# A change to a kernel

A Trainium2 kernel in raw Bass. Each change is traced through the code before it is run; then its result is given, and at the end why.

## The inputs

From the reference program:

~~~python
kernel_name = 'mk_conv_seq_d1_conv_nchw384_r4_a9dfc2'
~~~

The reference program's inputs, by name, type and shape:

~~~text
x: float32 [32, 96, 56, 56]
L0_conv_g1: float32 [96]
L0_conv_b1: float32 [96]
L0_conv_w_qkv: float32 [96, 288]
L0_conv_b_qkv: float32 [288]
L0_conv_w_proj: float32 [96, 96]
L0_conv_b_proj: float32 [96]
L0_conv_g2: float32 [96]
L0_conv_b2: float32 [96]
L0_conv_w_fc1: float32 [96, 192]
L0_conv_b_fc1: float32 [192]
L0_conv_w_fc2: float32 [192, 96]
L0_conv_b_fc2: float32 [96]
~~~

## The kernel

This version passes the check below. Parts that the changes do not touch are left out, as marked.

~~~python
from contextlib import ExitStack
import numpy as np
import concourse.bass as bass
import concourse.mybir as mybir
F32 = mybir.dt.float32
F16 = mybir.dt.float16
ALU = mybir.AluOpType
ACT = mybir.ActivationFunctionType
AX = mybir.AxisListType
C, SIDE, WS, SHIFT, NH = 96, 56, 7, 3, 12
HD = C // NH
L = WS * WS
BANDS = SIDE // WS
PAIRS = BANDS // 2
TURNS = 4
TOK = BANDS * L
PT = 2 * L
PART = TOK // 2
W1 = 64
PR = W1 + L
QUADS = NH // 4
HID = 2 * C
REST = HID - 128
HEAD = 3 * HD
MASK0, MAXROW = C, C + 4
QUAD = C // QUADS
CH = 4 * L
GROUP = PAIRS * CH
EPS = 1e-5
SCALE = HD ** -0.5
GAIN = 64.0
FULL = 128
FILL = 96
LOAD, ORDER, TURN, BACK, QK, KEYS, VALUES, SCORE, STACK, PROB, WEIGH = 9, 7, 6, 5, 4, 3, 2, 2, 2, 0, -1
AFTER = 8
BIAS = -4
HIDDEN, RESULT, STORE = (-5, -4), (-6, -5), (-7, -6)
N_CONST = 9 + 6 + 4 + 6
class Band:
    def __init__(self, i, c):
        self.i, self.c = i, c
    def count(self, per, add=0):
        return per * self.c + add if self.i is None else self.i * (TURNS * BANDS * per) + (per * self.c + add)
    def used(self, ring, per):
        fixed = (self.c // ring + 1) * per
        return fixed if self.i is None else self.i * (TURNS * BANDS // ring * per) + fixed
    def image(self):
        return self.c // BANDS if self.i is None else self.i * TURNS + self.c // BANDS
    def step(self, d):
        return Band(self.i, self.c + d)
    def last(self):
        return self.c % BANDS == BANDS - 1
def build(nc, x, g1, b1, wqkv, bqkv, wproj, bproj, g2, b2, wfc1, bfc1, wfc2, bfc2,
          ident_d, heads_d, rows_d, out):
    images = x.shape[0]
    NB = images * BANDS
    FIRST = 9
    rounds = (NB - FIRST - LOAD) // (TURNS * BANDS)
    ctx = ExitStack()
    with ctx:
        def sb(name, shape, dt=F32):
            return ctx.enter_context(nc.sbuf_tensor(name, shape, dt))
        def sem(name):
            return ctx.enter_context(nc.semaphore(name))
        ident = sb("ident", [128, 128])
        half = sb("half", [128, 2 * PAIRS])
        wraw, w1raw = sb("wraw", [C, 3 * C]), sb("w1raw", [C, HID])
        wide, wide1 = sb("wide", [FULL, 3 * C]), sb("wide1", [FULL, HID])
# ... lines 69 to 71 left out
        wp, w2 = sb("wp", [FULL, C]), sb("w2", [FULL, 3, C])
        vec = sb("vec", [C, 6])
        G1, B1, BP, G2, B2, BF = range(6)
        xr = sb("xr", [C, 4, WS, SIDE])
        xw = sb("xw", [C, 8, TOK])
        tok, xn = sb("tok", [PT, 2, 2, PAIRS, C]), sb("xn", [PT, 2, 2 * PAIRS, C])
        st, mv = sb("st", [PT, 2, 2 * PAIRS, 6]), sb("mv", [PT, 2, 2 * PAIRS, 2])
        ve, rs = sb("ve", [PT, 2, 2 * PAIRS]), sb("rs", [PT, 2, 2 * PAIRS])
        xfh, xfl = sb("xfh", [FULL, 4, 2, TOK], F16), sb("xfl", [FULL, 4, 2, TOK], F16)
        nat = sb("nat", [C, 4, 4, TOK], F16)
        kst = sb("kst", [FULL, 3, QUADS, TOK], F16)
        qbd = sb("qbd", [FULL, 2, NH, TOK], F16)
        kbd = sb("kbd", [FULL, 2, NH, TOK], F16)
        qst = sb("qst", [FULL, 3, QUADS, TOK], F16)
# ... lines 86 to 88 left out
        probs = sb("probs", [FULL, 2, QUADS, PAIRS, CH])
        rsum = sb("rsum", [PR, 2, 2 * NH])
        on = sb("on", [PR, 2, 2, C])
        oT = sb("oT", [FULL, TOK])
# ... lines 93 to 95 left out
        psum = ctx.enter_context(nc.psum_tensor("psum", [128, 8, 512], F32))
        A, B, D, O_BANK, V_BANK, O_HALF = 0, 2, 6, 4, 5, 256
        side = C * 3 * TOK
        stack_pages = nc.dram_tensor("stack_pages", [4, 2 * (side + 3 * TOK)], F16, kind="Internal").ap()
        q_stack = [stack_pages[n, 0:side].rearrange("(c m t) -> c m t", m=3, t=TOK) for n in range(4)]
        k_stack = [stack_pages[n, TOK + side:TOK + 2 * side].rearrange("(c m t) -> c m t", m=3, t=TOK) for n in range(4)]
        both_parts = [stack_pages[n, TOK:TOK + 2 * side].rearrange("(s c m t) -> c s m t", s=2, m=3, t=TOK)[:, :, 0:2, :] for n in range(4)]
        high_parts = [stack_pages[n].rearrange("(s r) -> s r", s=2)[:, 0:side].rearrange("s (c m t) -> c s m t", m=3, t=TOK)[:, :, 0, :] for n in range(4)]
        consts_in, filled, rows_one, vbd_zero, vbd_ones = sem("consts_in"), sem("filled"), sem("rows_one"), sem("vbd_zero"), sem("vbd_ones")
        psum_clear, weights_wide, weights_high, weights_set = sem("psum_clear"), sem("weights_wide"), sem("weights_high"), sem("weights_set")
        bias_made, bias_set = sem("bias_made"), sem("bias_set")
        x_in = [sem(f"x_in{n}") for n in range(8)]
        nat_out = [sem(f"nat_out{n}") for n in range(4)]
        high_out = [sem(f"high_out{n}") for n in range(4)]
        key_in = [sem(f"key_in{n}") for n in range(2)]
        stack_in = [sem(f"stack_in{n}") for n in range(4)]
        max_in = [sem(f"max_in{n}") for n in range(2)]
        y_out = [sem(f"y_out{n}") for n in range(8)]
        STACK_IN, KEY_IN = 5 * 16, 5 * 16
        X_IN = [16] * 7 + [2 * 16]
        passed = sem("passed")
        x_ordered, t_made, tokens_in = sem("x_ordered"), sem("t_made"), sem("tokens_in")
        bn_done, stats_done, eps_done, root_done, centred, normed = (sem(n) for n in ("bn_done", "stats_done", "eps_done", "root_done", "centred", "normed"))
        n_made, n_high, n_low = sem("n_made"), sem("n_high"), sem("n_low")
# ... lines 120 to 128 left out
        def steps(engine, step):
            for t in range(-LOAD, FIRST):
                step(Band(None, t))
            with engine.Fori(0, rounds) as i:
                for t in range(TURNS * BANDS):
                    step(Band(i, FIRST + t))
            for t in range(FIRST + TURNS * BANDS * rounds, NB - STORE[1]):
                step(Band(None, t))
        def has(b):
            return b.i is not None or 0 <= b.c < NB
        def turns(b):
            return b.i is not None or 0 <= b.c < NB + AFTER
        def wait(engine, s, value):
            if not isinstance(value, int) or value > 0:
                engine.wait_ge(s, value)
        def alone(engine):
            engine.sem_inc(passed, 1)
        def masked_slot(b):
            return 2 if b.last() else b.c % 2
        def odd(t):
            return t.c % 2 == 1
        def image_rows(b):
            r = (b.c % BANDS) * WS + SHIFT
            return [(0, r, WS - SHIFT), (WS - SHIFT, 0, SHIFT)] if b.last() else [(0, r, WS)]
        def three_parts(bank):
            return psum[:, bank:bank + 2, :].rearrange("p b (s r) -> p (b s) r", s=2)[:, 0:3, 0:PART]
        @block.sync
        def _(sp):
            def const(dst, src):
                sp.dma_start(dst, src).then_inc(consts_in, 16)
            def column(n, v):
                const(vec[:, n:n + 1], v.rearrange("(c a) -> c a", a=1))
            sp.wait_ge(filled, 1)
            const(ident[:, :], ident_d)
            const(wraw[:, :], wqkv)
            const(w1raw[:, :], wfc1)
            const(wp[0:C, :], wproj)
            const(w2[:, 0, :], wfc2[0:FULL, :])
            for m in range(2):
                const(w2[REST * m:REST * (m + 1), 1 + m, :], wfc2[FULL:HID, :])
            const(brow[C:C + 1, :], bqkv.rearrange("(a c) -> a c", a=1))
            const(brow1[C:C + 1, :], bfc1.rearrange("(a c) -> a c", a=1))
            for n, v in ((G1, g1), (B1, b1), (BP, bproj), (G2, g2), (B2, b2), (BF, bfc2)):
                column(n, v)
            for n in range(2):
                const(kbd[QUAD:QUAD + 4, n, :, :], rows_d[2, 0:4])
                const(qbd[MASK0:MAXROW, n, :, :], rows_d[2, 0:4])
            for n in range(3):
                const(qst[QUAD:QUAD + 4, n, :, :], rows_d[n // 2, 0:4, 0:QUADS, :])
                const(kst[MASK0:MAXROW + 1, n, :, :], rows_d[n // 2, :, 0:QUADS, :])
            sp.wait_ge(consts_in, 16 * N_CONST)
            def load_x(b):
                wait(sp, x_ordered, b.count(1, -3))
                alone(sp)
                for at, row, rows in image_rows(b):
                    sp.dma_start(xr[:, b.c % 4, at:at + rows, :], x[b.image(), :, row:row + rows, :]).then_inc(x_in[b.c % 8], 16)
            def key_blocks(b):
                n = b.c % 2
                wait(sp, s_made, b.count(QUADS, -QUADS))
                alone(sp)
                sp.wait_ge(high_out[b.c % 4], b.used(4, 16))
                alone(sp)
                sp.dma_start(qst[0:QUAD, masked_slot(b), :, :], q_stack[b.c % 4].rearrange("(c a) m t -> m a c t", c=QUADS)[0]).then_inc(key_in[n], 16)
                for h in range(4):
                    sp.dma_start(kbd[HD * h:HD * (h + 1), n, h:NH:4, :],
                                 k_stack[b.c % 4].rearrange("(c h d) m t -> h m d c t", c=QUADS, h=4)[h, 2]).then_inc(key_in[n], 16)
            def stacks(b):
                n = b.c % 4
                wait(sp, p_made, b.count(QUADS, -QUADS))
                alone(sp)
                sp.wait_ge(nat_out[n], b.used(4, 16))
                alone(sp)
                sp.dma_start(kst[0:C, masked_slot(b), :, :], k_stack[n].rearrange("(c a) m t -> (a m) c t", c=QUADS)).then_inc(stack_in[n], 16)
                for h in range(4):
                    sp.dma_start(qbd[HEAD * h:HEAD * (h + 1), b.c % 2, h:NH:4, :],
                                 q_stack[n].rearrange("(c h d) m t -> h (d m) c t", c=QUADS, h=4)[h]).then_inc(stack_in[n], 16)
            def maxima(b):
                n = b.c % 2
                sp.wait_ge(max_row, b.count(1, 1))
                alone(sp)
                sp.dma_start(qbd[MAXROW:MAXROW + 1, n, :, :], mrow[:, n, :]).then_inc(max_in[n], 16)
            def save_parts(b):
                n = b.c % 4
                wait(sp, stack_in[n], b.step(-4).used(4, STACK_IN))
                alone(sp)
                sp.wait_ge(qk_high, b.count(1, 1))
                alone(sp)
                sp.dma_start(high_parts[n], nat[:, n, 0:4:2, :]).then_inc(high_out[n], 16)
                sp.wait_ge(qk_low, b.count(1, 1))
                alone(sp)
                sp.dma_start(both_parts[n], nat[:, n, :, :].rearrange("c (s m) t -> c s m t", s=2)).then_inc(nat_out[n], 16)
            def store_y(b):
                sp.wait_ge(y_made, b.count(1, 1))
                alone(sp)
                for at, row, rows in image_rows(b):
                    sp.dma_start(out[b.image(), :, row:row + rows, :], yr[:, b.c % 2, at:at + rows, :]).then_inc(y_out[b.c % 8], 16)
            def step(t):
                for offset, stage in ((LOAD, load_x), (KEYS, key_blocks)):
                    if has(t.step(offset)):
                        stage(t.step(offset))
                if odd(t):
                    for offset in STORE:
                        if has(t.step(offset)):
                            store_y(t.step(offset))
                for offset, stage in ((STACK, stacks), (SCORE, maxima), (QK, save_parts)):
                    if has(t.step(offset)):
                        stage(t.step(offset))
# ... lines 236 to 239 left out
        def _(pool):
            nc.gpsimd.memset(half[:, :], -0.5)
            nc.gpsimd.memset(vbd[:, :, :, :, :], 0.0).then_inc(vbd_zero, 1)
            pool.wait_ge(vbd_zero, 1)
            nc.gpsimd.memset(vbd[0:L, :, :, 0, HD:HD + 1], GAIN)
            nc.gpsimd.memset(vbd[W1:PR, :, :, 1, HD:HD + 1], GAIN).then_inc(vbd_ones, 1)
            pool.wait_ge(vbd_ones, 1)
            pool.wait_ge(consts_in, 16 * N_CONST)
            def order_x(b):
                pool.wait_ge(x_in[b.c % 8], b.used(8, X_IN[b.c % 8]))
                alone(pool)
                wait(pool, f_made, b.count(1, -7))
                alone(pool)
                src, dst, inner = xr[:, b.c % 4, :, :], xw[:, b.c % 8, :], BANDS - 1
                nc.gpsimd.tensor_copy(dst[:, 0:inner * L].rearrange("c (w r s) -> c w r s", w=inner, r=WS),
                                      src[:, :, SHIFT:SHIFT + inner * WS].rearrange("c r (w s) -> c w r s", s=WS))
                end = dst[:, inner * L:TOK].rearrange("c (r s) -> c r s", r=WS)
                nc.gpsimd.tensor_copy(end[:, :, 0:WS - SHIFT], src[:, :, SIDE - WS + SHIFT:SIDE])
                nc.gpsimd.tensor_copy(end[:, :, WS - SHIFT:WS], src[:, :, 0:SHIFT]).then_inc(x_ordered, 1)
            def add_bias(b):
                pool.wait_ge(t_made, b.step(AFTER).count(1, 1))
                alone(pool)
                nc.gpsimd.tensor_scalar(f[:, b.c % 8, :], f[:, b.c % 8, :], vec[:, BF:BF + 1], None, ALU.add).then_inc(f_biased, 1)
            def normalise(b):
                n = b.c % 2
                wide_by_token = [PT, 2 * PAIRS, C]
                pool.wait_ge(stats_done, b.count(1, 1))
                alone(pool)
                nc.gpsimd.tensor_scalar(ve[:, n, :], mv[:, n, :, 1], EPS, None, ALU.add).then_inc(eps_done, 1)
                wait(pool, n_made, b.count(1, -1))
                alone(pool)
                nc.gpsimd.tensor_tensor(xn[:, n, :, :], tok[:, n, :, :, :].rearrange("t k p c -> t (k p) c"), mv[:, n, :, 0:1].to_broadcast(wide_by_token),
                                        ALU.subtract).then_inc(centred, 1)
                pool.wait_ge(eps_done, b.count(1, 1))
                alone(pool)
                nc.gpsimd.tensor_tensor(rs[:, n, :], ve[:, n, :], half[0:PT, :], ALU.pow).then_inc(root_done, 1)
                pool.wait_ge(root_done, b.count(1, 1))
                alone(pool)
                pool.wait_ge(centred, b.count(1, 1))
                alone(pool)
                nc.gpsimd.tensor_tensor(xn[:, n, :, :], xn[:, n, :, :], rs[:, n, :].rearrange("t (g a) -> t g a", a=1).to_broadcast(wide_by_token),
                                        ALU.mult).then_inc(normed, 1)
            def step(t):
                if turns(t.step(TURN)):
                    normalise(t.step(TURN))
                if has(t.step(ORDER)):
                    order_x(t.step(ORDER))
                if has(t.step(BIAS)):
                    add_bias(t.step(BIAS))
            steps(pool, step)
        @block.tensor
        def _(pe):
            pe.wait_ge(consts_in, 16 * N_CONST)
            pe.wait_ge(psum_clear, 1)
            pe.wait_ge(rows_one, 1)
            nc.tensor.matmul(psum[C:C + 1, 1, 0:3 * C], vec[:, B1:B1 + 1], wraw[:, :], start=True, stop=True)
            nc.tensor.matmul(psum[C:C + 1, 2, 0:HID], vec[:, B2:B2 + 1], w1raw[:, :], start=True, stop=True).then_inc(bias_made, 1)
            pe.wait_ge(weights_set, 1)
            pe.wait_ge(vbd_ones, 1)
            def three(dst, high, low, b, kind):
                for n, (weights, tokens) in enumerate(((high, xfh), (high, xfl), (low, xfh))):
                    last = nc.tensor.matmul(dst, weights, tokens[:, b.c % 4, kind, :], start=n == 0, stop=n == 2)
                return last
            def most_and_rest(bank, high, low, b, kind):
                products = ((high, xfh), (high, xfl), (low, xfh))
                for n, (weights, tokens) in enumerate(products):
                    nc.tensor.matmul(three_parts(bank)[:, 0:2, :], weights[:, 0:FULL], tokens[:, b.c % 4, kind, :].rearrange("c (s t) -> c s t", s=2),
                                     start=n == 0, stop=n == 2)
                for n, (weights, tokens) in enumerate(products):
                    for s in range(2):
                        last = nc.tensor.matmul(psum[REST * s:REST * (s + 1), bank + 1, 0:PART], weights[:, FULL:FULL + REST], tokens[:, b.c % 4, kind, s * PART:(s + 1) * PART],
                                                start=n == 0, stop=n == 2)
                return last
            def values(t):
                b = t.step(VALUES)
                if not has(b):
                    return
                pe.wait_ge(n_low, b.count(1, 1))
                if has(t.step(WEIGH - 1)):
                    pe.wait_ge(f_made, t.step(WEIGH - 1).count(1, 1))
# ... lines 320 to 327 left out
                last.then_inc(v_made, 1)
            def scores(t, u):
                b = t.step(SCORE)
                if not has(b):
                    return
                if u == 0:
                    pe.wait_ge(key_in[b.c % 2], b.used(2, KEY_IN))
                    if odd(t):
                        if has(t.step(QK - 1)):
                            pe.wait_ge(qk_low, t.step(QK - 1).count(1, 1))
                    elif has(t.step(HIDDEN[1] - 1)):
                        pe.wait_ge(gelu_done, t.step(HIDDEN[1] - 1).count(1, 1))
                wait(pe, s_maxed, b.count(QUADS, u))
                for p in range(PAIRS):
                    for w in range(2):
# ... lines 343 to 345 left out
                last.then_inc(s_made, 1)
            def shifted(t, u):
                b = t.step(PROB)
                if not has(b):
                    return
                if u == 0:
                    pe.wait_ge(stack_in[b.c % 4], b.used(4, STACK_IN))
                    pe.wait_ge(max_in[b.c % 2], b.used(2, 16))
                    pe.wait_ge(n_low, t.step(BACK - 1).count(1, 1))
                wait(pe, exp_done, b.count(QUADS, u))
                for p in range(PAIRS):
                    for w in range(2):
                        toks = slice((2 * p + w) * L, (2 * p + w + 1) * L)
                        last = nc.tensor.matmul(psum[W1 * w:W1 * w + L, B + p // 2, p % 2 * CH:(p % 2 + 1) * CH],
                                                kst[:, masked_slot(b), u, toks], qbd[:, b.c % 2, 4 * u:4 * u + 4, toks], start=True, stop=True)
                last.then_inc(p_made, 1)
            def weighted(t, d):
                b = t.step(WEIGH)
                if not has(b):
                    return
                if d == 0:
                    pe.wait_ge(v_in, b.count(2, 2))
                    pe.wait_ge(exp_done, b.count(QUADS, QUADS))
                    wait(pe, o_in, b.count(2))
                for h in range(NH):
                    for n in range(2):
                        p = 2 * d + n
                        dst = psum[W1 * n:W1 * n + L, O_BANK, O_HALF * d:O_HALF * d + 2 * NH * (HD + 1)].rearrange("t (w h e) -> t w h e", w=2, h=NH)
# ... lines 374 to 376 left out
            def turn(t):
# ... lines 378 to 385 left out
                if odd(t):
                    if has(t.step(STORE[1])):
                        pe.wait_ge(y_made, t.step(STORE[1]).count(1, 1))
                    else:
                        wait(pe, tokens_in, b.count(1))
                else:
                    wait(pe, tokens_in, b.count(1))
                    if has(t.step(QK - 1)):
                        pe.wait_ge(qk_low, t.step(QK - 1).count(1, 1))
# ... lines 395 to 400 left out
            def back(t):
# ... lines 402 to 404 left out
                pe.wait_ge(normed, b.count(1, 1))
                if odd(t):
                    wait(pe, gelu_done, t.step(HIDDEN[1]).count(1, 1)) if has(t.step(HIDDEN[1])) else None
                if has(t.step(PROB)):
                    pe.wait_ge(exp_done, t.step(PROB).count(QUADS, QUADS))
                wait(pe, n_low, b.count(1))
                for kind in range(2):
                    for p in range(PAIRS):
                        last = nc.tensor.transpose(psum[0:C, B + kind, p * PT:(p + 1) * PT], xn[:, b.c % 2, kind * PAIRS + p, :], ident[0:PT, 0:PT])
                last.then_inc(n_made, 1)
            def queries_keys(t):
                b = t.step(QK)
                if not has(b):
                    return
                at = D if odd(t) else A
                pe.wait_ge(n_low, b.count(1, 1))
                if odd(t):
                    pe.wait_ge(tokens_in, t.step(TURN).count(1, 1))
                elif has(t.step(SCORE)):
                    pe.wait_ge(s_maxed, t.step(SCORE).count(QUADS, QUADS))
                for m in range(2):
                    last = three(psum[0:C, at + m, 0:TOK], wh[:, m * C:(m + 1) * C], wl[:, m * C:(m + 1) * C], b, 0)
                last.then_inc(qk_made, 1)
            def max_transpose(t):
                b = t.step(SCORE)
                if not has(b):
                    return
                pe.wait_ge(s_maxed, b.count(QUADS, QUADS))
                pe.wait_ge(v_in, t.step(VALUES).count(2, 2))
                alone(pe)
                nc.tensor.transpose(psum[0:NH * PAIRS, V_BANK, 0:PR], nmax[:, b.c % 2, :], ident[0:PR, 0:PR]).then_inc(mt_made, 1)
            def out_transposes(t):
                b = t.step(WEIGH)
                if not has(b):
                    return
                pe.wait_ge(o_normed, b.count(1, 1))
                alone(pe)
                for d in range(2):
                    for w in range(2):
                        n = 2 * d + w
                        last = nc.tensor.transpose(psum[0:C, O_BANK, n * 2 * W1:n * 2 * W1 + PR], on[:, d, w, :], ident[0:PR, 0:PR])
                last.then_inc(ot_made, 1)
            def project(t):
                b = t.step(WEIGH)
                if not has(b):
                    return
                pe.wait_ge(o_in, b.count(2, 2))
                if has(t.step(SCORE)):
                    pe.wait_ge(max_row, t.step(SCORE).count(1, 1))
                nc.tensor.matmul(psum[0:C, V_BANK, 0:TOK], wp[:, :], oT[:, :], start=True, stop=True).then_inc(proj_made, 1)
            def expand(t, n):
                b = t.step(HIDDEN[n])
                if not has(b):
                    return
                if n == 0:
                    pe.wait_ge(n_low, b.step(1 + AFTER).count(1, 1))
                    if has(t.step(PROB)):
                        pe.wait_ge(exp_done, t.step(PROB).count(QUADS, QUADS))
                elif has(t.step(SCORE)):
                    pe.wait_ge(s_maxed, t.step(SCORE).count(QUADS, QUADS))
                last = most_and_rest((B, A)[n], w1h, w1l, b, 1)
                last.then_inc(fc1_made, 1)
# ... lines 467 to 481 left out
            def step(t):
                if odd(t):
                    shifted(t, 0)
                    values(t)
                    scores(t, 0)
                    weighted(t, 0)
                    shifted(t, 1)
                    scores(t, 1)
                    weighted(t, 1)
                    shifted(t, 2)
                    scores(t, 2)
                    turn(t)
                    expand(t, 0)
                    expand(t, 1)
                    max_transpose(t)
                    out_transposes(t)
                    back(t)
                    queries_keys(t)
                    project(t)
                else:
                    scores(t, 0)
                    weighted(t, 0)
                    shifted(t, 0)
                    values(t)
                    scores(t, 1)
                    shifted(t, 1)
                    weighted(t, 1)
                    shifted(t, 2)
                    scores(t, 2)
                    turn(t)
                    out_transposes(t)
                    back(t)
                    max_transpose(t)
                    queries_keys(t)
                    project(t)
                    contract(t, 0)
                    contract(t, 1)
            steps(pe, step)
        @block.scalar
        def _(act):
            act.wait_ge(weights_set, 1)
            act.wait_ge(vbd_ones, 1)
            def value_blocks(t):
                b = t.step(VALUES)
                act.wait_ge(v_made, b.count(1, 1))
                for w in range(2):
                    rows = slice(W1 * w, W1 * w + L)
                    nc.scalar.activation(vbd[rows, b.c % 4, :, w, 0:HD], psum[rows, V_BANK, 0:PAIRS * C].rearrange("t (h d) -> t h d", d=HD),
                                         ACT.Copy).then_inc(v_in, 1)
            def exps(t, u):
                b = t.step(PROB)
                act.wait_ge(p_made, b.count(QUADS, u + 1))
                nc.scalar.activation(probs[0:PR, b.c % 2, u, :, :].rearrange("j (g q) k -> j g (q k)", g=2), psum[0:PR, B:B + 2, 0:2 * CH],
                                     ACT.Exp).then_inc(exp_done, 1)
            def by_token(t):
                b = t.step(TURN)
                act.wait_ge(t_made, b.count(1, 1))
                wait(act, normed, b.count(1, -1))
                nc.scalar.activation(tok[:, b.c % 2, :, :, :].rearrange("t k p c -> t k (p c)"), psum[0:PT, D:D + 2, 0:PAIRS * C], ACT.Copy).then_inc(tokens_in, 1)
            def back_high(t):
                b = t.step(BACK)
                act.wait_ge(n_made, b.count(1, 1))
                nc.scalar.activation(xfh[0:C, b.c % 4, :, :], psum[0:C, B:B + 2, 0:TOK], ACT.Copy).then_inc(n_high, 1)
            def queries_keys_high(t):
                b = t.step(QK)
                at = D if odd(t) else A
                act.wait_ge(qk_made, b.count(1, 1))
                wait(act, nat_out[b.c % 4], b.step(-4).used(4, 16))
                wait(act, high_out[b.c % 4], b.step(-4).used(4, 16))
                nc.scalar.activation(nat[0:C, b.c % 4, 0:4:2, :], psum[0:C, at:at + 2, 0:TOK], ACT.Copy, scale=1 / GAIN).then_inc(qk_high, 1)
            def max_rows(t):
                b = t.step(SCORE)
                act.wait_ge(mt_made, b.count(1, 1))
                wait(act, max_in[b.c % 2], b.step(-2).used(2, 16))
                nc.scalar.activation(mrow[:, b.c % 2, :].rearrange("h (w t) -> h w t", w=2),
                                     psum[0:NH * PAIRS, V_BANK, 0:2 * W1].rearrange("h (w t) -> h w t", w=2)[:, :, 0:L],
                                     ACT.Copy).then_inc(max_row, 1)
            def out_by_channel(t):
                b = t.step(WEIGH)
                act.wait_ge(ot_made, b.count(1, 1))
                for d in range(2):
                    nc.scalar.activation(oT[0:C, d * 2 * PT:(d + 1) * 2 * PT].rearrange("c (p w t) -> c p w t", p=2, w=2),
                                         psum[0:C, O_BANK, d * 4 * W1:(d + 1) * 4 * W1].rearrange("c (w p t) -> c p w t", w=2, p=2)[:, :, :, 0:L],
                                         ACT.Copy).then_inc(o_in, 1)
            def gelu(t, n):
                b = t.step(HIDDEN[n])
                at = (B, A)[n]
                act.wait_ge(fc1_made, b.count(1, 1))
                nc.scalar.activation(hid[:, b.c % 2, :, :], three_parts(at), ACT.Gelu, scale=1 / GAIN).then_inc(gelu_done, 1)
            def step(t):
                def run(offset, stage, *more):
                    if has(t.step(offset)):
                        stage(t, *more)
                run(PROB, exps, 0)
                if odd(t):
                    run(VALUES, value_blocks)
                    run(PROB, exps, 1)
                    run(PROB, exps, 2)
                    run(HIDDEN[0], gelu, 0)
                    run(HIDDEN[1], gelu, 1)
                    run(WEIGH, out_by_channel)
                    run(SCORE, max_rows)
                    if turns(t.step(BACK)):
                        back_high(t)
                    run(QK, queries_keys_high)
                else:
                    run(PROB, exps, 1)
                    run(VALUES, value_blocks)
                    run(PROB, exps, 2)
                    if turns(t.step(TURN)):
                        by_token(t)
                    run(WEIGH, out_by_channel)
                    run(SCORE, max_rows)
                    run(QK, queries_keys_high)
                    if turns(t.step(BACK)):
                        back_high(t)
            steps(act, step)
        @block.vector
        def _(dve):
            for a in (kbd, qbd, qst):
                nc.vector.memset(a[:, :, :, :], 0.0)
            nc.vector.memset(w2[:, 1:3, :], 0.0)
            for a in (wide, wide1, wp, xfh, xfl, oT, kst, probs):
                last = nc.vector.memset(a[FILL:FULL], 0.0)
            last.then_inc(filled, 1)
            dve.wait_ge(filled, 1)
            nc.vector.memset(xfh[C:C + 1, :, :, :], 1.0).then_inc(rows_one, 1)
            nc.vector.memset(psum[:, :, :], 1.0).then_inc(psum_clear, 1)
            dve.wait_ge(consts_in, 16 * N_CONST)
            g = vec[:, G1:G1 + 1]
            nc.vector.tensor_scalar(wide[0:C, 0:C], wraw[:, 0:C], g, SCALE * GAIN, ALU.mult, ALU.mult)
            nc.vector.tensor_scalar(wide[0:C, C:3 * C], wraw[:, C:3 * C], g, GAIN, ALU.mult, ALU.mult)
            nc.vector.tensor_scalar(wide1[0:C, :], w1raw[:, :], vec[:, G2:G2 + 1], GAIN, ALU.mult, ALU.mult)
            dve.wait_ge(bias_made, 1)
            nc.vector.tensor_tensor(brow1[C:C + 1, :], psum[C:C + 1, 2, 0:HID], brow1[C:C + 1, :], ALU.add)
            nc.vector.tensor_tensor(brow[C:C + 1, :], psum[C:C + 1, 1, 0:3 * C], brow[C:C + 1, :], ALU.add).then_inc(bias_set, 1)
            dve.wait_ge(bias_set, 1)
            nc.vector.tensor_scalar(wide1[C:C + 1, :], brow1[C:C + 1, :], GAIN, None, ALU.mult)
            nc.vector.tensor_scalar(wide[C:C + 1, 0:C], brow[C:C + 1, 0:C], SCALE * GAIN, None, ALU.mult)
            nc.vector.tensor_scalar(wide[C:C + 1, C:3 * C], brow[C:C + 1, C:3 * C], GAIN, None, ALU.mult).then_inc(weights_wide, 1)
            dve.wait_ge(weights_wide, 1)
            nc.vector.tensor_copy(w1h[:, :], wide1[:, :])
            nc.vector.tensor_copy(wh[:, :], wide[:, :]).then_inc(weights_high, 1)
            dve.wait_ge(weights_high, 1)
            nc.vector.tensor_tensor(w1l[:, :], wide1[:, :], w1h[:, :], ALU.subtract)
            nc.vector.tensor_tensor(wl[:, :], wide[:, :], wh[:, :], ALU.subtract).then_inc(weights_set, 1)
            def maxima(t, u):
                b = t.step(SCORE)
                dve.wait_ge(s_made, b.count(QUADS, u + 1))
                dst = nmax[:, b.c % 2, 16 * u:16 * u + 16].rearrange("i (h g q) -> i g q h", h=4, g=2)
                nc.vector.tensor_reduce(dst, psum[0:PR, A:A + 2, 0:2 * CH].rearrange("i g (q h j) -> i g q h j", q=2, j=L),
                                        axis=AX.X, op=ALU.max, negate=True).then_inc(s_maxed, 1)
            def divide(t):
                b = t.step(WEIGH)
                dve.wait_ge(pv_made, b.count(2, 2))
                src = psum[0:PR, O_BANK, 0:2 * O_HALF].rearrange("t (d r) -> t d r", d=2)[:, :, 0:2 * NH * (HD + 1)].rearrange("t d (n e) -> t d n e", e=HD + 1)
                nc.vector.reciprocal(rsum[:, :, :].rearrange("t d (n e) -> t d n e", e=1), src[:, :, :, HD:HD + 1]).then_inc(o_inverted, 1)
                dve.wait_ge(o_inverted, b.count(1, 1))
                nc.vector.tensor_tensor(on[:, :, :, :].rearrange("t d w (h e) -> t d (w h) e", e=HD), src[:, :, :, 0:HD],
                                        rsum[:, :, :].rearrange("t d (n e) -> t d n e", e=1).to_broadcast([PR, 2, 2 * NH, HD]), ALU.mult).then_inc(o_normed, 1)
            def by_token(t):
                b = t.step(TURN)
                dve.wait_ge(t_made, b.count(1, 1))
                wait(dve, normed, b.count(1, -1))
                nc.vector.tensor_copy(tok[:, b.c % 2, :, :, :].rearrange("t k p c -> t k (p c)"), psum[0:PT, D:D + 2, 0:PAIRS * C]).then_inc(tokens_in, 1)
            def stats(t):
                b = t.step(TURN)
                n = b.c % 2
                wait(dve, centred, b.count(1, -1))
                dve.wait_ge(tokens_in, b.count(1, 1))
                for g in range(2 * PAIRS):
                    last = nc.vector.bn_stats(st[:, n, g, :], tok[:, n, g // PAIRS, g % PAIRS, :])
                last.then_inc(bn_done, 1)
                dve.wait_ge(bn_done, b.count(1, 1))
                alone(dve)
                for g in range(2 * PAIRS):
                    last = nc.vector.bn_aggr(mv[:, n, g, :], st[:, n, g, :])
                last.then_inc(stats_done, 1)
            def back_low(t):
                b = t.step(BACK)
                dve.wait_ge(n_high, b.count(1, 1))
                nc.vector.tensor_tensor(xfl[0:C, b.c % 4, :, :], psum[0:C, B:B + 2, 0:TOK], xfh[0:C, b.c % 4, :, :], ALU.subtract).then_inc(n_low, 1)
            def queries_keys_low(t):
                b = t.step(QK)
                at = D if odd(t) else A
                dve.wait_ge(qk_high, b.count(1, 1))
                parts = nat[0:C, b.c % 4, :, :]
                nc.vector.scalar_tensor_tensor(out=parts[:, 1:4:2, :], in0=psum[0:C, at:at + 2, 0:TOK], scalar=1 / GAIN, in1=parts[:, 0:4:2, :],
                                               op0=ALU.mult, op1=ALU.subtract).then_inc(qk_low, 1)
            def residual(t):
                b = t.step(WEIGH)
                dve.wait_ge(proj_made, b.count(1, 1))
                wait(dve, y_made, b.count(1, -7))
                nc.vector.scalar_tensor_tensor(out=f[:, b.c % 8, :], in0=psum[0:C, V_BANK, 0:TOK], scalar=vec[:, BP:BP + 1], in1=xw[:, b.c % 8, :],
                                               op0=ALU.add, op1=ALU.add).then_inc(f_made, 1)
            def result(t, n):
                b = t.step(STORE[n])
                dve.wait_ge(fc2_made, b.count(1, 1))
                dve.wait_ge(f_biased, b.count(1, 1))
                back = b.step(-2)
                wait(dve, y_out[back.c % 8], back.used(8, X_IN[back.c % 8])) if has(back) else None
                dst, src, res, inner = yr[:, b.c % 2, :, :], psum[0:C, D + n, 0:TOK], f[:, b.c % 8, :], BANDS - 1
                parts = [(dst[:, :, SHIFT:SHIFT + inner * WS].rearrange("c r (w s) -> c w r s", s=WS),
# ... lines 685 to 691 left out
            def step(t):
                def run(at, offset, stage, *more):
                    if has(at.step(offset)):
                        stage(at, *more)
                before = t.step(-1)
                run(before, WEIGH, residual)
                if odd(t):
                    if turns(before.step(BACK)):
                        back_low(before)
                    run(before, QK, queries_keys_low)
                    run(t, STORE[0], result, 0)
                    run(t, SCORE, maxima, 0)
                    run(t, STORE[1], result, 1)
                    run(t, SCORE, maxima, 1)
                else:
                    run(t, SCORE, maxima, 0)
                    run(before, QK, queries_keys_low)
                    run(t, SCORE, maxima, 1)
                run(t, WEIGH, divide)
                run(t, SCORE, maxima, 2)
                if turns(t.step(TURN)):
                    if odd(t):
                        by_token(t)
                    stats(t)
                if odd(t) and turns(t.step(BACK)):
                    back_low(t)
            steps(dve, step)
def constants():
    ident = np.eye(128, dtype=np.float32)
    heads = np.ones((1, 1), np.float32)
    rows = np.zeros((3, 5, NH, TOK), np.float16)
    for w in range(BANDS):
        for r in range(WS):
            for s in range(WS):
                lower, right = r >= WS - SHIFT, w == BANDS - 1 and s >= WS - SHIFT
                t = w * L + r * WS + s
                rows[2, 2 * lower + right, :, t] = 1
                for region in range(4):
                    rows[0, region, :, t] = 0 if region % 2 == right else -100
                    rows[1, region, :, t] = 0 if region == 2 * lower + right else -100
    rows[0:2, 4] = 1
    return ident, heads, rows
_INS = ["x"] + ["L0_conv_" + n for n in ("g1", "b1", "w_qkv", "b_qkv", "w_proj", "b_proj", "g2", "b2", "w_fc1", "b_fc1", "w_fc2", "b_fc2")]
def kernel(**inputs):
# ... lines 736 to 741 left out
    for name, a in given.items():
        arrays[f"in_{name}_dram"] = a
        args.append(nc.dram_tensor(f"in_{name}_dram", a.shape, mybir.dt.from_np(a.dtype), kind="ExternalInput").ap())
    args.append(nc.dram_tensor("out_0_dram", given["x"].shape, F32, kind="ExternalOutput").ap())
# ... lines 746 to 749 left out
~~~

## The check

Each version is built for the chip and then run in the instruction-level simulator with its race detector on. The run must end, and the outputs must be finite and agree with the reference within bounds. A version can fail by a data race, a semaphore race, a deadlock, NaN or inf, wrong values, a read of memory that it has not written, or a refusal by the build. The simulator fills memory that was never written with NaN and refuses most reads of bytes that still belong to an earlier tile.

## Change 1, to the kernel above

~~~diff
--- before.py
+++ after.py
@@ -35,7 +35,7 @@
 AFTER = 8
 BIAS = -4
 HIDDEN, RESULT, STORE = (-5, -4), (-6, -5), (-7, -6)
-N_CONST = 9 + 6 + 4 + 6
+N_CONST = 8 + 6
 class Band:
     def __init__(self, i, c):
         self.i, self.c = i, c
@@ -102,6 +102,8 @@
         both_parts = [stack_pages[n, TOK:TOK + 2 * side].rearrange("(s c m t) -> c s m t", s=2, m=3, t=TOK)[:, :, 0:2, :] for n in range(4)]
         high_parts = [stack_pages[n].rearrange("(s r) -> s r", s=2)[:, 0:side].rearrange("s (c m t) -> c s m t", m=3, t=TOK)[:, :, 0, :] for n in range(4)]
         consts_in, filled, rows_one, vbd_zero, vbd_ones = sem("consts_in"), sem("filled"), sem("rows_one"), sem("vbd_zero"), sem("vbd_ones")
+        probs_zero = sem("probs_zero")
+        keys_zero, key_masks, stacks_zero, stack_masks = sem("keys_zero"), sem("key_masks"), sem("stacks_zero"), sem("stack_masks")
         psum_clear, weights_wide, weights_high, weights_set = sem("psum_clear"), sem("weights_wide"), sem("weights_high"), sem("weights_set")
         bias_made, bias_set = sem("bias_made"), sem("bias_set")
         x_in = [sem(f"x_in{n}") for n in range(8)]
@@ -145,6 +147,10 @@
             engine.sem_inc(passed, 1)
         def masked_slot(b):
             return 2 if b.last() else b.c % 2
+        def first(t, step):
+            return t.i is None and t.c == step
+        def kinds(b):
+            return 2 if has(b.step(-AFTER)) else 1
         def odd(t):
             return t.c % 2 == 1
         def image_rows(b):
@@ -158,8 +164,8 @@
                 sp.dma_start(dst, src).then_inc(consts_in, 16)
             def column(n, v):
                 const(vec[:, n:n + 1], v.rearrange("(c a) -> c a", a=1))
-            sp.wait_ge(filled, 1)
             const(ident[:, :], ident_d)
+            sp.dma_start(xr[:, 0, :, :], x[0, :, SHIFT:SHIFT + WS, :]).then_inc(x_in[0], 16)
             const(wraw[:, :], wqkv)
             const(w1raw[:, :], wfc1)
             const(wp[0:C, :], wproj)
@@ -170,14 +176,23 @@
             const(brow1[C:C + 1, :], bfc1.rearrange("(a c) -> a c", a=1))
             for n, v in ((G1, g1), (B1, b1), (BP, bproj), (G2, g2), (B2, b2), (BF, bfc2)):
                 column(n, v)
-            for n in range(2):
-                const(kbd[QUAD:QUAD + 4, n, :, :], rows_d[2, 0:4])
-                const(qbd[MASK0:MAXROW, n, :, :], rows_d[2, 0:4])
-            for n in range(3):
-                const(qst[QUAD:QUAD + 4, n, :, :], rows_d[n // 2, 0:4, 0:QUADS, :])
-                const(kst[MASK0:MAXROW + 1, n, :, :], rows_d[n // 2, :, 0:QUADS, :])
-            sp.wait_ge(consts_in, 16 * N_CONST)
+            sp.wait_ge(filled, 1)
+            sp.dma_start(xfh[C:C + 1, :, :, :].rearrange("a n k t -> a (n k) t"), rows_d[0, 4:5, 0:8, :]).then_inc(rows_one, 16)
+            def key_mask_rows():
+                sp.wait_ge(keys_zero, 1)
+                for n in range(2):
+                    sp.dma_start(kbd[QUAD:QUAD + 4, n, :, :], rows_d[2, 0:4]).then_inc(key_masks, 16)
+                for n in range(3):
+                    sp.dma_start(qst[QUAD:QUAD + 4, n, :, :], rows_d[n // 2, 0:4, 0:QUADS, :]).then_inc(key_masks, 16)
+            def stack_mask_rows():
+                sp.wait_ge(stacks_zero, 1)
+                for n in range(2):
+                    sp.dma_start(qbd[MASK0:MAXROW, n, :, :], rows_d[2, 0:4]).then_inc(stack_masks, 16)
+                for n in range(3):
+                    sp.dma_start(kst[MASK0:MAXROW + 1, n, :, :], rows_d[n // 2, :, 0:QUADS, :]).then_inc(stack_masks, 16)
             def load_x(b):
+                if b.i is None and b.c == 0:
+                    return
                 wait(sp, x_ordered, b.count(1, -3))
                 alone(sp)
                 for at, row, rows in image_rows(b):
@@ -223,6 +238,10 @@
                 for at, row, rows in image_rows(b):
                     sp.dma_start(out[b.image(), :, row:row + rows, :], yr[:, b.c % 2, at:at + rows, :]).then_inc(y_out[b.c % 8], 16)
             def step(t):
+                if first(t, -KEYS):
+                    key_mask_rows()
+                if first(t, -STACK):
+                    stack_mask_rows()
                 for offset, stage in ((LOAD, load_x), (KEYS, key_blocks)):
                     if has(t.step(offset)):
                         stage(t.step(offset))
@@ -244,7 +263,6 @@
             nc.gpsimd.memset(vbd[0:L, :, :, 0, HD:HD + 1], GAIN)
             nc.gpsimd.memset(vbd[W1:PR, :, :, 1, HD:HD + 1], GAIN).then_inc(vbd_ones, 1)
             pool.wait_ge(vbd_ones, 1)
-            pool.wait_ge(consts_in, 16 * N_CONST)
             def order_x(b):
                 pool.wait_ge(x_in[b.c % 8], b.used(8, X_IN[b.c % 8]))
                 alone(pool)
@@ -257,32 +275,37 @@
                 nc.gpsimd.tensor_copy(end[:, :, 0:WS - SHIFT], src[:, :, SIDE - WS + SHIFT:SIDE])
                 nc.gpsimd.tensor_copy(end[:, :, WS - SHIFT:WS], src[:, :, 0:SHIFT]).then_inc(x_ordered, 1)
             def add_bias(b):
+                if first(b, 0):
+                    pool.wait_ge(consts_in, 16 * N_CONST)
                 pool.wait_ge(t_made, b.step(AFTER).count(1, 1))
                 alone(pool)
                 nc.gpsimd.tensor_scalar(f[:, b.c % 8, :], f[:, b.c % 8, :], vec[:, BF:BF + 1], None, ALU.add).then_inc(f_biased, 1)
             def normalise(b):
-                n = b.c % 2
-                wide_by_token = [PT, 2 * PAIRS, C]
+                n, groups = b.c % 2, kinds(b) * PAIRS
+                wide_by_token = [PT, groups, C]
                 pool.wait_ge(stats_done, b.count(1, 1))
                 alone(pool)
-                nc.gpsimd.tensor_scalar(ve[:, n, :], mv[:, n, :, 1], EPS, None, ALU.add).then_inc(eps_done, 1)
+                nc.gpsimd.tensor_scalar(ve[:, n, 0:groups], mv[:, n, 0:groups, 1], EPS, None, ALU.add).then_inc(eps_done, 1)
                 wait(pool, n_made, b.count(1, -1))
                 alone(pool)
-                nc.gpsimd.tensor_tensor(xn[:, n, :, :], tok[:, n, :, :, :].rearrange("t k p c -> t (k p) c"), mv[:, n, :, 0:1].to_broadcast(wide_by_token),
+                nc.gpsimd.tensor_tensor(xn[:, n, 0:groups, :], tok[:, n, :, :, :].rearrange("t k p c -> t (k p) c")[:, 0:groups, :], mv[:, n, 0:groups, 0:1].to_broadcast(wide_by_token),
                                         ALU.subtract).then_inc(centred, 1)
                 pool.wait_ge(eps_done, b.count(1, 1))
                 alone(pool)
-                nc.gpsimd.tensor_tensor(rs[:, n, :], ve[:, n, :], half[0:PT, :], ALU.pow).then_inc(root_done, 1)
+                nc.gpsimd.tensor_tensor(rs[:, n, 0:groups], ve[:, n, 0:groups], half[0:PT, 0:groups], ALU.pow).then_inc(root_done, 1)
                 pool.wait_ge(root_done, b.count(1, 1))
                 alone(pool)
                 pool.wait_ge(centred, b.count(1, 1))
                 alone(pool)
-                nc.gpsimd.tensor_tensor(xn[:, n, :, :], xn[:, n, :, :], rs[:, n, :].rearrange("t (g a) -> t g a", a=1).to_broadcast(wide_by_token),
+                nc.gpsimd.tensor_tensor(xn[:, n, 0:groups, :], xn[:, n, 0:groups, :], rs[:, n, 0:groups].rearrange("t (g a) -> t g a", a=1).to_broadcast(wide_by_token),
                                         ALU.mult).then_inc(normed, 1)
             def step(t):
+                filling = t.i is None and t.c < 0
+                if filling and has(t.step(ORDER)):
+                    order_x(t.step(ORDER))
                 if turns(t.step(TURN)):
                     normalise(t.step(TURN))
-                if has(t.step(ORDER)):
+                if not filling and has(t.step(ORDER)):
                     order_x(t.step(ORDER))
                 if has(t.step(BIAS)):
                     add_bias(t.step(BIAS))
@@ -291,11 +314,8 @@
         def _(pe):
             pe.wait_ge(consts_in, 16 * N_CONST)
             pe.wait_ge(psum_clear, 1)
-            pe.wait_ge(rows_one, 1)
             nc.tensor.matmul(psum[C:C + 1, 1, 0:3 * C], vec[:, B1:B1 + 1], wraw[:, :], start=True, stop=True)
             nc.tensor.matmul(psum[C:C + 1, 2, 0:HID], vec[:, B2:B2 + 1], w1raw[:, :], start=True, stop=True).then_inc(bias_made, 1)
-            pe.wait_ge(weights_set, 1)
-            pe.wait_ge(vbd_ones, 1)
             def three(dst, high, low, b, kind):
                 for n, (weights, tokens) in enumerate(((high, xfh), (high, xfl), (low, xfh))):
                     last = nc.tensor.matmul(dst, weights, tokens[:, b.c % 4, kind, :], start=n == 0, stop=n == 2)
@@ -331,6 +351,8 @@
                 if not has(b):
                     return
                 if u == 0:
+                    if first(b, 0):
+                        pe.wait_ge(key_masks, 5 * 16)
                     pe.wait_ge(key_in[b.c % 2], b.used(2, KEY_IN))
                     if odd(t):
                         if has(t.step(QK - 1)):
@@ -349,6 +371,8 @@
                 if not has(b):
                     return
                 if u == 0:
+                    if first(b, 0):
+                        pe.wait_ge(stack_masks, 5 * 16)
                     pe.wait_ge(stack_in[b.c % 4], b.used(4, STACK_IN))
                     pe.wait_ge(max_in[b.c % 2], b.used(2, 16))
                     pe.wait_ge(n_low, t.step(BACK - 1).count(1, 1))
@@ -364,6 +388,8 @@
                 if not has(b):
                     return
                 if d == 0:
+                    if first(b, 0):
+                        pe.wait_ge(probs_zero, 1)
                     pe.wait_ge(v_in, b.count(2, 2))
                     pe.wait_ge(exp_done, b.count(QUADS, QUADS))
                     wait(pe, o_in, b.count(2))
@@ -408,7 +434,7 @@
                 if has(t.step(PROB)):
                     pe.wait_ge(exp_done, t.step(PROB).count(QUADS, QUADS))
                 wait(pe, n_low, b.count(1))
-                for kind in range(2):
+                for kind in range(kinds(b)):
                     for p in range(PAIRS):
                         last = nc.tensor.transpose(psum[0:C, B + kind, p * PT:(p + 1) * PT], xn[:, b.c % 2, kind * PAIRS + p, :], ident[0:PT, 0:PT])
                 last.then_inc(n_made, 1)
@@ -417,6 +443,9 @@
                 if not has(b):
                     return
                 at = D if odd(t) else A
+                if first(b, 0):
+                    pe.wait_ge(weights_set, 1)
+                    pe.wait_ge(rows_one, 16)
                 pe.wait_ge(n_low, b.count(1, 1))
                 if odd(t):
                     pe.wait_ge(tokens_in, t.step(TURN).count(1, 1))
@@ -519,10 +548,10 @@
             steps(pe, step)
         @block.scalar
         def _(act):
-            act.wait_ge(weights_set, 1)
-            act.wait_ge(vbd_ones, 1)
             def value_blocks(t):
                 b = t.step(VALUES)
+                if first(b, 0):
+                    act.wait_ge(vbd_ones, 1)
                 act.wait_ge(v_made, b.count(1, 1))
                 for w in range(2):
                     rows = slice(W1 * w, W1 * w + L)
@@ -537,11 +566,11 @@
                 b = t.step(TURN)
                 act.wait_ge(t_made, b.count(1, 1))
                 wait(act, normed, b.count(1, -1))
-                nc.scalar.activation(tok[:, b.c % 2, :, :, :].rearrange("t k p c -> t k (p c)"), psum[0:PT, D:D + 2, 0:PAIRS * C], ACT.Copy).then_inc(tokens_in, 1)
+                nc.scalar.activation(tok[:, b.c % 2, 0:kinds(b), :, :].rearrange("t k p c -> t k (p c)"), psum[0:PT, D:D + kinds(b), 0:PAIRS * C], ACT.Copy).then_inc(tokens_in, 1)
             def back_high(t):
                 b = t.step(BACK)
                 act.wait_ge(n_made, b.count(1, 1))
-                nc.scalar.activation(xfh[0:C, b.c % 4, :, :], psum[0:C, B:B + 2, 0:TOK], ACT.Copy).then_inc(n_high, 1)
+                nc.scalar.activation(xfh[0:C, b.c % 4, 0:kinds(b), :], psum[0:C, B:B + kinds(b), 0:TOK], ACT.Copy).then_inc(n_high, 1)
             def queries_keys_high(t):
                 b = t.step(QK)
                 at = D if odd(t) else A
@@ -598,15 +627,13 @@
             steps(act, step)
         @block.vector
         def _(dve):
-            for a in (kbd, qbd, qst):
-                nc.vector.memset(a[:, :, :, :], 0.0)
-            nc.vector.memset(w2[:, 1:3, :], 0.0)
-            for a in (wide, wide1, wp, xfh, xfl, oT, kst, probs):
+            nc.vector.memset(psum[:, :, :], 1.0).then_inc(psum_clear, 1)
+            nc.vector.memset(w2[REST:FULL, 1, :], 0.0)
+            nc.vector.memset(w2[0:REST, 2, :], 0.0)
+            for a in (wide, wide1, wp, xfh, xfl, oT):
                 last = nc.vector.memset(a[FILL:FULL], 0.0)
             last.then_inc(filled, 1)
             dve.wait_ge(filled, 1)
-            nc.vector.memset(xfh[C:C + 1, :, :, :], 1.0).then_inc(rows_one, 1)
-            nc.vector.memset(psum[:, :, :], 1.0).then_inc(psum_clear, 1)
             dve.wait_ge(consts_in, 16 * N_CONST)
             g = vec[:, G1:G1 + 1]
             nc.vector.tensor_scalar(wide[0:C, 0:C], wraw[:, 0:C], g, SCALE * GAIN, ALU.mult, ALU.mult)
@@ -625,6 +652,13 @@
             dve.wait_ge(weights_high, 1)
             nc.vector.tensor_tensor(w1l[:, :], wide1[:, :], w1h[:, :], ALU.subtract)
             nc.vector.tensor_tensor(wl[:, :], wide[:, :], wh[:, :], ALU.subtract).then_inc(weights_set, 1)
+            def key_zeros():
+                nc.vector.memset(kbd[:, :, :, :], 0.0)
+                nc.vector.memset(qst[:, :, :, :], 0.0).then_inc(keys_zero, 1)
+            def stack_zeros():
+                nc.vector.memset(qbd[:, :, :, :], 0.0)
+                nc.vector.memset(kst[FILL:FULL], 0.0).then_inc(stacks_zero, 1)
+                nc.vector.memset(probs[FILL:FULL], 0.0).then_inc(probs_zero, 1)
             def maxima(t, u):
                 b = t.step(SCORE)
                 dve.wait_ge(s_made, b.count(QUADS, u + 1))
@@ -643,24 +677,24 @@
                 b = t.step(TURN)
                 dve.wait_ge(t_made, b.count(1, 1))
                 wait(dve, normed, b.count(1, -1))
-                nc.vector.tensor_copy(tok[:, b.c % 2, :, :, :].rearrange("t k p c -> t k (p c)"), psum[0:PT, D:D + 2, 0:PAIRS * C]).then_inc(tokens_in, 1)
+                nc.vector.tensor_copy(tok[:, b.c % 2, 0:kinds(b), :, :].rearrange("t k p c -> t k (p c)"), psum[0:PT, D:D + kinds(b), 0:PAIRS * C]).then_inc(tokens_in, 1)
             def stats(t):
                 b = t.step(TURN)
-                n = b.c % 2
+                n, groups = b.c % 2, kinds(b) * PAIRS
                 wait(dve, centred, b.count(1, -1))
                 dve.wait_ge(tokens_in, b.count(1, 1))
-                for g in range(2 * PAIRS):
+                for g in range(groups):
                     last = nc.vector.bn_stats(st[:, n, g, :], tok[:, n, g // PAIRS, g % PAIRS, :])
                 last.then_inc(bn_done, 1)
                 dve.wait_ge(bn_done, b.count(1, 1))
                 alone(dve)
-                for g in range(2 * PAIRS):
+                for g in range(groups):
                     last = nc.vector.bn_aggr(mv[:, n, g, :], st[:, n, g, :])
                 last.then_inc(stats_done, 1)
             def back_low(t):
                 b = t.step(BACK)
                 dve.wait_ge(n_high, b.count(1, 1))
-                nc.vector.tensor_tensor(xfl[0:C, b.c % 4, :, :], psum[0:C, B:B + 2, 0:TOK], xfh[0:C, b.c % 4, :, :], ALU.subtract).then_inc(n_low, 1)
+                nc.vector.tensor_tensor(xfl[0:C, b.c % 4, 0:kinds(b), :], psum[0:C, B:B + kinds(b), 0:TOK], xfh[0:C, b.c % 4, 0:kinds(b), :], ALU.subtract).then_inc(n_low, 1)
             def queries_keys_low(t):
                 b = t.step(QK)
                 at = D if odd(t) else A
@@ -715,6 +749,10 @@
                     stats(t)
                 if odd(t) and turns(t.step(BACK)):
                     back_low(t)
+                if first(t, -TURN):
+                    key_zeros()
+                if first(t, 1 - TURN):
+                    stack_zeros()
             steps(dve, step)
 def constants():
     ident = np.eye(128, dtype=np.float32)
~~~

### Trace

1. Hunks in order.
- `N_CONST` goes from 25 to 8 + 6 = 14.
- Five zero and mask semaphores appear, plus helpers `first` and `kinds`.
- SP: the `filled` wait moves below the constants. Band 0's x load is issued early on `x_in[0]`. Masks go to `key_masks` and `stack_masks`, the ones row of `xfh` comes by DMA on `rows_one`, and SP's `consts_in` wait goes.
- Pool: the `consts_in` wait moves to `add_bias(0)`. `normalise` shrinks to `groups`, and `order_x` goes first while filling.
- PE: waits move to first uses, and `back` loops over `kinds(b)`.
- ACT: preamble waits go, and copies are narrowed.
- DVE: the psum memset comes first. The memsets of `kbd`, `qst`, `qbd`, `kst` and `probs` move to t = -6 and -5.

2. Who increments `consts_in` now? The old sum: ident, wraw, w1raw, wp, `w2[:, 0, :]`, two in `for m in range(2)`, brow, brow1 make 9. The six `column` calls give 15, and mask rows 4 + 6 give 25. That equals the old 9 + 6 + 4 + 6, so the count method is right. After the change the ten mask DMAs use other semaphores and the early x load uses `x_in[0]`. None of the first nine is removed, nor any column. So 15 DMAs post 15 * 16 = 240, while every wait asks 16 * 14 = 224.

3. Could something else hold back the waiter? SP issues all 15 with no wait between them. PE opens with `pe.wait_ge(consts_in, 16 * N_CONST)`, and DVE likewise after `filled`. The Trainium skill's DMA page (DMA: Bandwidth & Descriptors) says that completion is not FIFO per issuing engine and that an intermediate value does not tell which data has landed. The value 224 can be made by any mixture of increments from the 15 transfers. wraw, for example, may be one engine short while a `vec` column's increments fill the gap. No wait anywhere asks 240. Even if the DMAs were to complete in issue order, `column(BF, bfc2)` is the fifteenth and would remain unordered with the waits. Its reader is Pool's `add_bias`, whose only `consts_in` wait is again 224. This is a wait that different increments can meet, with increments unordered against it. Reads such as PE's `vec[:, B1:B1 + 1]` and `wraw` after it are unprotected too.

4. Do constants now collide with memsets, with `filled` no longer first? wp takes 0:96, its memset 96:128. w2 slot 1 has its DMA on 0:64 and memset on `REST:FULL` = 64:128; slot 2 is the reverse. wraw, w1raw, ident and vec have no memset. All are disjoint.

5. The ones row: `rows_d[0, 4:5, 0:8, :]` is [1, 8, TOK] of 1.0 from `rows[0:2, 4] = 1`, into `xfh[C:C+1]` viewed as 8 rows of TOK. SP waits `filled` after the 96:128 memset. PE waits `rows_one` at 16, the whole of one DMA, before queries of band 0.

6. Early x load: b = 0 gives rows 3..9 of image 0 into slot 0, 16 on `x_in[0]`. `load_x` returns for band 0 only, so `used(8, 16)` = 16 still holds. Band 8 brings 32.

7. Key masks: DVE at t = -6 clears `kbd` and `qst` and increments `keys_zero`. SP at t = -3 waits for it before both masks and `key_blocks(0)`. Masks cover 32:36, keys 0:32. PE asks 5 * 16 of 2 + 3 DMAs, the full total. At t = -2 SP's `stacks(0)` follows the `stacks_zero` wait, and `stack_masks` also totals 5 * 16. `kst` mask rows 96:101 do not meet stack rows 0:96.

8. `probs[FILL:FULL]` is cleared after the `stacks_zero` increment, and ACT writes `probs[0:PR]`, 113 rows, with no `probs_zero` wait. Is exp 0 ordered? `shifted(0, 0)` waits `max_in`, fed by `max_row`, by `mt_made`, by `s_maxed`. DVE's maxima for band 0 come at t = -2, after the t = -5 memset on its strict FIFO queue. The chain covers the write.

9. `kinds`: bands 0 to 7 use kind 0 only, band 8 onwards both, since `has(b.step(-8))` is true. At band 0 `groups` = 4 and stats, normalise and back all agree. `expand` for band b waits `n_low` of at least b + 9, so kind 1 in slot b % 4 was filled by turn b + 8. Lines of `turn` are partly left out. Bands past NB still use 2.

10. Pool reorder: at t = -7 `order_x(0)` runs. For t < 0 the band is at most 6, so `f_made` is asked for -1 or less, no wait. Later t keeps the old order, so no cycle forms here. PE's first `turn` at t = -6 writes banks 6 and 7 at most, bias rows use banks 1 and 2. `back` into banks 2 and 3 needs `normed`, hence DVE's stats, after DVE's bias reads.

11. PE reads wp and oT only after `weights_set`, waited at queries 0, which follows `filled` on DVE. ACT's vbd writes wait for `vbd_ones`. Both moved waits are in time.

12. Weighing: the surviving fault is the constant 14 against 15 DMAs. It is met at the first instructions of PE and DVE, on every schedule, as a threshold below the total of unordered increments. The later data races on vec and the weights follow from it. The forecast is a semaphore race report, with a data race on a constant as the alternative.

Verdict before the run: it fails with a semaphore race (chance of passing: 4 in 100).

### Result

The version failed with a semaphore race.

~~~text
SemaphoreRace: PE (I-4526) waits for semaphore $100 consts_in >= 224, which can be met by SP (I-52) (incremented it to 16), SP (I-54) (incremented it to 32), SP (I-55) (incremented it to 48), SP (I-56) (incremented it to 64), SP (I-57) (incremented it to 80), SP (I-58) (incremented it to 96), SP (I-59) (incremented it to 112), SP (I-60) (incremented it to 128), SP (I-61) (incremented it to 144), SP (I-62) (incremented it to 160), SP (I-63) (incremented it to 176), SP (I-64) (incremented it to 192), SP (I-65) (incremented it to 208), SP (I-66) (incremented it to 224) and also by SP (I-54) (incremented it to 32), SP (I-55) (incremented it to 48), SP (I-56) (incremented it to 64), SP (I-57) (incremented it to 80), SP (I-58) (incremented it to 96), SP (I-59) (incremented it to 112), SP (I-60) (incremented it to 128), SP (I-61) (incremented it to 144), SP (I-62) (incremented it to 160), SP (I
~~~

## Trying a fix

Step 2 found it: `N_CONST = 8 + 6` counts 14 of 15 constant DMAs. Hence PE (I-4526) asks `consts_in >= 224`, which SP (I-52) to (I-66) can meet in the printed first mixture, while the full total is 240. The message is cut.

~~~diff
--- before.py
+++ after.py
@@ -36,5 +36,5 @@
 BIAS = -4
 HIDDEN, RESULT, STORE = (-5, -4), (-6, -5), (-7, -6)
-N_CONST = 8 + 6
+N_CONST = 9 + 6
 class Band:
     def __init__(self, i, c):
~~~

Nine constants and six columns post 15 * 16 = 240, and the waits of PE, DVE and Pool then all ask for that whole total, so no mixture can meet them early. No DMA elsewhere feeds `consts_in`, so 240 is the whole total, and these 15 DMAs reach it. The risk is a second fault behind this one, such as the moved `probs` memset against ACT's exps or the narrowed `kinds` copies; the code orders the former through `s_maxed`, so a pass is expected. Chance of passing: 91 in 100.

The patched version passed the check.

The pass confirms that 240 can be reached and that this count was the only fault the check met; the patched version was not run on a chip. The patch cures the fault: each `consts_in` wait now asks for all 15 DMAs. It gives up no part of the change, and one constant mends the waits of PE, DVE and Pool together. The moved `probs` memset and the narrowed `kinds` copies passed with it, though no run tested either alone. The first mixture in the message has 14 increments, by SP (I-52) and SP (I-54) to (I-66); SP (I-53) is not among them.

## Why change 1 failed

A wait on a semaphore that several DMAs share must count every increment that is ordered neither after the wait nor after the increments that the wait counts; otherwise different sets of increments can meet it. Here no constant DMA is ordered in either way, so the wait must ask for the full total. The message shows that the check demands this. The Trainium skill's DMA page gives the reason: completion is not FIFO per issuing engine. Before the change, `9 + 6 + 4 + 6` matched the 25 DMAs exactly. On a chip, a lower threshold could let a stale constant be read (not run).

The trace in hindsight. The forecast was right. Steps 2 and 3 decided it.

Step 1 says of PE that "waits move to first uses". That is not so for `pe.wait_ge(vbd_ones, 1)`, which is dropped: `weighted` waits `v_in`, which ACT increments after its own wait for `vbd_ones`.

Step 10 rests on a guess: "PE's first `turn` at t = -6 writes banks 6 and 7" concerns lines left out of `turn`. ACT reads only `D:D + kinds(b)`, bank 6, for that band.

The other rewrites in steps 4 to 11 stand unchanged in the patched version, which passed, so the check found no fault in them. The data race on a constant that step 12 named as the alternative did not show there.

To carry over. When a change moves DMAs off a shared completion semaphore, recount every remaining increment, loops included. Compare each wait with 16 times the number of DMAs that are not ordered after it or after the increments it counts. Among DMAs with no such order, a threshold one DMA short lets any one transfer be the missing one.
